# A change to a kernel

A Trainium2 kernel in Tile for eight cores. Each change is traced through the code before it is run; then its result is given, and at the end why.

## The inputs

From the reference program:

~~~python
kernel_name = 'mk_seq_postln_d1_jaxref_r8_5f2724'
_drawn_inputs = setup_float32
def setup_float32(seed: int=0):
    np.random.seed(seed)
    _w = jnp.asarray
    def _L0_attn_setup():
        import jax, jax.numpy as jnp
        import numpy as np
        D_MODEL = 128
        N_HEADS = 16
        HEAD_DIM = D_MODEL // N_HEADS
        key = jax.random.key(0)
        ks = jax.random.split(key, 5)
        x = jax.random.normal(ks[0], (2, 256, D_MODEL), dtype=jnp.float32)
        s_in = 1.0 / np.sqrt(D_MODEL)
        qkv_w = jax.random.uniform(ks[1], (3 * D_MODEL, D_MODEL), jnp.float32, -s_in, s_in)
        qkv_b = jax.random.uniform(ks[2], (3 * D_MODEL,), jnp.float32, -s_in, s_in)
        out_w = jax.random.uniform(ks[3], (D_MODEL, D_MODEL), jnp.float32, -s_in, s_in)
        out_b = jax.random.uniform(ks[4], (D_MODEL,), jnp.float32, -s_in, s_in)
        return {'x': x, 'qkv_w': qkv_w, 'qkv_b': qkv_b, 'out_w': out_w, 'out_b': out_b}
    _L0_attn_in = _L0_attn_setup()
    def _L0_ffn_setup():
        import jax, jax.numpy as jnp
        import numpy as np
        E = 8
        TOPK = 2
        def _moe_forward(x, Wg, W1, W2, W3):
            B, S, D = x.shape
            xt = x.reshape(-1, D)
            T = xt.shape[0]
            logits = xt @ Wg.T
            scores = jax.nn.softmax(logits, axis=-1)
            w, idx = jax.lax.top_k(scores, TOPK)
            w = w / (w.sum(axis=-1, keepdims=True) + 1e-20)
            cw = jnp.zeros((T, E), xt.dtype).at[jnp.arange(T)[:, None], idx].add(w)
            h = jax.nn.silu(jnp.einsum('td,ehd->teh', xt, W1)) * jnp.einsum('td,ehd->teh', xt, W3)
            out = jnp.einsum('teh,edh->ted', h, W2)
            y = jnp.einsum('te,ted->td', cw, out)
            return y.reshape(B, S, D)
        key = jax.random.key(0)
        k0, k1, k2, k3, k4 = jax.random.split(key, 5)
        B, S, D, H = (1, 256, 128, 352)
        scale = 0.02
        x = jax.random.normal(k0, (B, S, D), jnp.float32)
        Wg = jax.random.normal(k1, (E, D), jnp.float32) * scale
        W1 = jax.random.normal(k2, (E, H, D), jnp.float32) * scale
        W2 = jax.random.normal(k3, (E, D, H), jnp.float32) * scale
        W3 = jax.random.normal(k4, (E, H, D), jnp.float32) * scale
        return {'x': x, 'Wg': Wg, 'W1': W1, 'W2': W2, 'W3': W3}
    _L0_ffn_in = _L0_ffn_setup()
    _d = {'L0_attn_x': _L0_attn_in['x'], 'L0_attn_qkv_w': _L0_attn_in['qkv_w'], 'L0_attn_qkv_b': _L0_attn_in['qkv_b'], 'L0_attn_out_w': _L0_attn_in['out_w'], 'L0_attn_out_b': _L0_attn_in['out_b'], 'L0_ffn_Wg': _L0_ffn_in['Wg'], 'L0_ffn_W1': _L0_ffn_in['W1'], 'L0_ffn_W2': _L0_ffn_in['W2'], 'L0_ffn_W3': _L0_ffn_in['W3']}
    _x0 = _d['L0_attn_x']
    _d['L0_attn_x'] = jax.random.normal(jax.random.fold_in(jax.random.key(0), 1), (32, 256, 128), dtype=_x0.dtype)
    del _x0
    return _d
def setup_float32(seed=0):
    import zlib
    import numpy as np
    out = dict(_drawn_inputs(seed))
    spreads = {}
    factors = {'L0_ffn_Wg': 8.0, 'L0_ffn_W1': 8.0, 'L0_ffn_W2': 8.0, 'L0_ffn_W3': 8.0}
    for name, (base, spread) in spreads.items():
        noise = np.random.default_rng([zlib.crc32(name.encode()), seed]).standard_normal(out[name].shape)
        drawn = base * np.exp(spread * noise) if base else spread * noise
        out[name] = jnp.asarray(drawn.astype(out[name].dtype))
    for name, factor in factors.items():
        out[name] = (out[name] * factor).astype(out[name].dtype)
    return out
def setup_inputs():
    return {k: jnp.asarray(v).astype(jnp.bfloat16) for k, v in setup_float32(0).items()}
~~~

## The kernel

This version passes the check below.

~~~python
import numpy as np
import ml_dtypes
import concourse.bass as bass
from concourse import mybir
from contextlib import ExitStack
F32 = mybir.dt.float32
BF = mybir.dt.bfloat16
I32 = mybir.dt.int32
U32 = mybir.dt.uint32
ACT = mybir.ActivationFunctionType
ALU = mybir.AluOpType
AX = mybir.AxisListType
ET = mybir.EngineType
NB = 4
S = 256
T = NB * S
D = 128
H = 16
E = 8
HID = 352
NF = E * HID // 128
SCALE = 1.0 / float(np.sqrt(8.0))
SAFE = 60.0
NS = 5
PATHB = (1, 4, 6, 9)
YLAG = 4
EPS = 1e-5
def input_shard_spec():
    return {"L0_attn_x": (("core_a", "core_b", "hbm"), None, None)}
def _consts():
    p = np.arange(128)
    cf = np.zeros((128, 48), np.float32)
    for j in range(4):
        cf[:, j] = (p % 32) // 8 == j
        cf[:, 4 + j] = ((p % 32) // 8 == (j + 1) % 4) & (p % 8 == 0)
    cf[:, 8] = EPS
    cf[:, 16:32] = (p[:, None] // 8 == np.arange(16)[None, :])
    cf[:, 32:40] = np.arange(8)[None, :]
    cf[:, 40:48] = np.arange(8)[None, :]
    cb = np.zeros((128, 256), np.float32)
    cb[:, :128] = np.eye(128)
    cb[:, 128:] = np.eye(128) - 1.0 / 128
    neg = np.where(p[None, :] > p[:, None], np.float32(-3e38), np.float32(0)).astype(np.float32)
    return cf, cb.astype(ml_dtypes.bfloat16), neg
def kernel(tc, ins, outs):
    nc = tc.nc
    with ExitStack() as es:
        _body(tc, nc, es, ins, outs[0])
def _body(tc, nc, es, ins, out):
    x = ins["L0_attn_x"][:, :, :].flatten_outer_dims()
    cf_np, cb_np, neg_np = _consts()
    cf_d = nc.inline_tensor(cf_np, name="cf_d")
    cb_d = nc.inline_tensor(cb_np, name="cb_d")
    neg_d = nc.inline_tensor(neg_np, name="neg_d")
    sb = es.enter_context(tc.tile_pool(name="sb", bufs=1))
    wk = es.enter_context(tc.tile_pool(name="wk", bufs=2))
    psm = es.enter_context(tc.tile_pool(name="psm", bufs=1, space=bass.MemoryType.PSUM))
    psa_cm = tc.tile_pool(name="psa", bufs=2, space=bass.MemoryType.PSUM)
    psa = psa_cm.__enter__()
    def big():
        return psa.tile([128, 2, 512], F32, name="big", tag="big", bufs=2)
    turn = [0, 0, True]
    def slot(tag, i, shape, dt):
        turn[i] += 1
        if turn[2] and turn[i] % 2 == 0:
            return psa.tile(shape, dt, name=tag + "b", tag=tag + "b", bufs=1)
        return psm.tile(shape, dt, name=tag, tag=tag, bufs=1)
    def misc(shape, dt=F32):
        return slot("misc", 0, shape, dt)
    def acc(shape):
        return slot("acc", 1, shape, F32)
    kept = {}
    def pt(name, b, shape, dt):
        if (name, b) not in kept:
            kept[name, b] = sb.tile(shape, dt, name="%s%d" % (name, b))
        return kept[name, b]
    xT = sb.tile([128, T], BF, name="xT")
    qkvn = sb.tile([128, 3, 128], BF, name="qkvn")
    cb = sb.tile([128, 256], BF, name="cb")
    cf = sb.tile([128, 48], F32, name="cf")
    bqkv = sb.tile([128, 3], BF, name="bqkv")
    wo = sb.tile([128, 128], BF, name="wo")
    wg = sb.tile([8, 128], BF, name="wg")
    bo = sb.tile([128, 1], BF, name="bo")
    w1t = sb.tile([128, E * HID], BF, name="w1t")
    w3t = sb.tile([128, E * HID], BF, name="w3t")
    w2n = sb.tile([128, E, HID], BF, name="w2n")
    w2t = sb.tile([128, NF, 128], BF, name="w2t")
    neg = sb.tile([128, 128], F32, name="neg")
    nc.sync.dma_start_transpose(xT[:, None, :], x)
    nc.scalar.dma_start(out=cb[:], in_=cb_d[:, :])
    nc.scalar.dma_start(out=qkvn[:], in_=ins["L0_attn_qkv_w"][:, :].rearrange("(c p) d -> p c d", p=128))
    nc.gpsimd.dma_start(out=cf[:], in_=cf_d[:, :])
    nc.gpsimd.dma_start(out=bqkv[:], in_=ins["L0_attn_qkv_b"][:].rearrange("(c p) -> p c", p=128))
    nc.sync.dma_start(out=wo[:], in_=ins["L0_attn_out_w"][:, :])
    nc.sync.dma_start(out=wg[:], in_=ins["L0_ffn_Wg"][:, :])
    nc.sync.dma_start(out=bo[:], in_=ins["L0_attn_out_b"][:].rearrange("(p c) -> p c", c=1))
    nc.sync.dma_start_transpose(w1t[:, None, :], ins["L0_ffn_W1"][:, :, :].flatten_outer_dims())
    nc.sync.dma_start_transpose(w3t[:, None, :], ins["L0_ffn_W3"][:, :, :].flatten_outer_dims())
    nc.sync.dma_start(out=w2n[:], in_=ins["L0_ffn_W2"][:, :, :].rearrange("e d h -> d e h"))
    nc.sync.dma_start(out=neg[:], in_=neg_d[:, :])
    nc.sync.dma_start_transpose(w2t[:], w2n[:].rearrange("d e h -> d (e h)"))
    ident = cb[:, 0:128]
    QK = sb.tile([128, NB, 2, S], BF, name="QK")
    Qp = sb.tile([128, 4, T], BF, name="Qp")
    SQ = sb.tile([128, NB, 2, S], BF, name="SQ")
    CG = sb.tile([128, 144], BF, name="CG")
    WO2 = sb.tile([128, 144], BF, name="WO2")
    brow = sb.tile([1, 144], BF, name="brow")
    flag = sb.tile([1, 1], I32, name="flag")
    qkvT = sb.tile([128, 3, 128], BF, name="qkvT")
    warm = sb.tile([1, 8], F32, name="warm")
    dummy = sb.tile([128, 512], BF, name="dummy")
    ones1 = sb.tile([1, 128], BF, name="ones1")
    VV = sb.tile([128, 4 * NB, 8, 18], BF, name="VV")
    mask = sb.tile([128, 64], BF, name="mask")
    nmask = sb.tile([128, 64], BF, name="nmask")
    hsum = sb.tile([128, 32], BF, name="hsum")
    identf = sb.tile([128, 128], F32, name="identf")
    mhalf = sb.tile([128, 2, 1], F32, name="mhalf")
    def setup():
        nc.vector.memset(warm[:], 0.0)
        nc.scalar.activation(warm[:], warm[:], ACT.Exp)
        nc.vector.memset(dummy[:], 0.0)
        nc.vector.memset(ones1[:], 1.0)
        nc.vector.memset(mhalf[:], -0.5)
        nc.gpsimd.memset(mask[:], 3e38)
        nc.gpsimd.memset(nmask[:], 0.0)
        for hf in (slice(0, 64), slice(64, 128)):
            nc.gpsimd.affine_select(out=nmask[hf, :], in_=nmask[hf, :], pattern=[[1, 64]], base=0, channel_multiplier=-1, compare_op=ALU.is_ge, fill=-3e38)
            nc.gpsimd.affine_select(out=mask[hf, :], in_=mask[hf, :], pattern=[[1, 64]], base=0, channel_multiplier=-1, compare_op=ALU.is_ge, fill=0.0)
        nc.vector.memset(VV[:, 0:4], 0.0)
        nc.vector.memset(VV[0:64, 0:4, :, 8:9], 1.0)
        nc.vector.memset(VV[64:128, 0:4, :, 17:18], 1.0)
        nc.gpsimd.memset(VV[:, 4:16], 0.0)
        nc.gpsimd.memset(VV[0:64, 4:16, :, 8:9], 1.0)
        nc.gpsimd.memset(VV[64:128, 4:16, :, 17:18], 1.0)
        wps = big()
        for i in range(7):
            nc.tensor.matmul(wps[:, 0, :], lhsT=dummy[:, 0:128], rhs=dummy[:], start=True, stop=True)
    def setup2():
        nc.gpsimd.memset(hsum[:], 0.0)
        nc.gpsimd.tensor_copy(out=hsum[:, 0:16], in_=cf[:, 16:32])
        nc.gpsimd.tensor_copy(out=identf[:], in_=ident)
    def prep_w():
        pw = misc([128, 3, 128], BF)
        for c in range(3):
            nc.tensor.transpose(pw[:, c, :], qkvn[:, c, :], ident)
        nc.vector.tensor_copy(out=qkvT[:], in_=pw[:])
    held = {}
    def qk_pe(b):
        for w in range(2):
            pq = held["qk", b, w] = misc([128, S])
            nc.tensor.matmul(pq[:], lhsT=qkvT[:, w, :], rhs=xT[:, b * S:b * S + S], start=True, stop=True)
    def qk_cp(b, w, act=False):
        pq = held.pop(("qk", b, w))
        if act:
            nc.scalar.activation(QK[:, b, w, :], pq[:], ACT.Identity, bias=bqkv[:, w:w + 1])
        else:
            nc.vector.tensor_scalar(out=QK[:, b, w, :], in0=pq[:], scalar1=bqkv[:, w:w + 1], scalar2=None, op0=ALU.add)
    def pad(b, js, eng):
        cs = slice(b * S, b * S + S)
        for j in js:
            eng.tensor_scalar(out=Qp[:, j, cs], in0=QK[:, b, 0, :], scalar1=cf[:, j:j + 1], scalar2=None, op0=ALU.mult)
    def prep_v(b):
        pv = misc([128, 4, 64])
        w0 = qkvT[:, 2, :].rearrange("c (p a d) -> c a p d", a=2, d=8)
        w2 = qkvT[:, 2, :].rearrange("c (g a m) -> c a g m", g=2, a=2)
        for k in range(4):
            c0 = b * S + 64 * k
            for a in range(2):
                nc.tensor.matmul(pv[64 * a:64 * a + 64, k, :], lhsT=xT[:, c0:c0 + 64], rhs=w2[:, a] if k == 2 else w0[:, a], start=True, stop=True)
        for a in range(2):
            nc.vector.tensor_copy(out=VV[64 * a:64 * a + 64, 4 * b:4 * b + 4, :, 9 * a:9 * a + 8],
                                  in_=pv[64 * a:64 * a + 64, :, :].rearrange("p k (h d) -> p k h d", d=8))
    wgT = sb.tile([128, 8], BF, name="wgT")
    def small_w():
        nc.vector.tensor_copy(out=CG[:, 0:128], in_=cb[:, 128:256])
        pw = misc([128, 8], BF)
        nc.tensor.transpose(pw[:], wg[:], cb[0:8, 0:8])
        nc.vector.tensor_copy(out=wgT[:], in_=pw[:])
    def small_w1():
        pg = misc([128, 8])
        nc.tensor.matmul(pg[:], lhsT=cb[:, 128:256], rhs=wgT[:], start=True, stop=True)
        nc.vector.tensor_copy(out=CG[:, 128:136], in_=pg[:])
        nc.vector.tensor_tensor(out=CG[:, 136:144], in0=pg[:], in1=CG[:, 128:136], op=ALU.subtract)
    def small_w2():
        pwo = misc([128, 144])
        nc.tensor.matmul(pwo[:], lhsT=wo[:], rhs=CG[:], start=True, stop=True)
        g2 = sb.tile([128, 144], F32, name="g2")
        nc.vector.tensor_copy(out=g2[:], in_=pwo[:])
        nc.vector.tensor_copy(out=WO2[:, 0:128], in_=g2[:, 0:128])
        nc.vector.tensor_tensor(out=g2[:, 128:136], in0=g2[:, 128:136], in1=g2[:, 136:144], op=ALU.add)
        nc.vector.tensor_copy(out=WO2[:, 128:136], in_=g2[:, 128:136])
        nc.vector.tensor_tensor(out=WO2[:, 136:144], in0=g2[:, 128:136], in1=WO2[:, 128:136], op=ALU.subtract)
    def small_w3():
        pb = misc([1, 144])
        nc.tensor.matmul(pb[:], lhsT=bo[:], rhs=CG[:], start=True, stop=False)
        nc.tensor.matmul(pb[:], lhsT=bqkv[:, 2:3], rhs=WO2[:], start=False, stop=True)
        nc.vector.tensor_copy(out=brow[:], in_=pb[:])
    def bound1(b, eng):
        eng.tensor_tensor(out=SQ[:, b], in0=QK[:, b], in1=QK[:, b], op=ALU.mult)
    nmax = sb.tile([128, 1], F32, name="nmax")
    bmax = sb.tile([1, 1], F32, name="bmax")
    def bound2():
        pn = misc([128, 512])
        for b in range(NB):
            nc.tensor.matmul(pn[32 * b:32 * b + 32, :], lhsT=hsum[:], rhs=SQ[:, b].rearrange("p w q -> p (w q)"), start=True, stop=True)
        nc.vector.tensor_reduce(out=nmax[:], in_=pn[:], axis=AX.X, op=ALU.max)
    def bound3():
        pbd = misc([1, 128])
        nc.tensor.matmul(pbd[:], lhsT=nmax[:], rhs=identf[:], start=True, stop=True)
        nc.vector.tensor_reduce(out=bmax[:], in_=pbd[:], axis=AX.X, op=ALU.max)
        nc.vector.tensor_scalar(out=flag[:], in0=bmax[:], scalar1=SAFE / SCALE, scalar2=None, op0=ALU.is_le)
    def g_s(k, Kp=None):
        b, r = k // NS, k % NS
        jj, gg = r // 2, r % 2
        Sp = big()
        def mm(o, g, j, kt, start):
            rg = slice(32 * g, 32 * g + 32)
            k0 = b * S + 64 * kt
            lhsT = QK[rg, b, 1, 64 * kt:64 * kt + 64] if Kp is None else Kp[rg, j, k0:k0 + 64]
            nc.tensor.matmul(o, lhsT=lhsT, rhs=Qp[rg, j, k0:(b + 1) * S], start=start, stop=True, skip_group_check=True)
        if r == 4:
            for j in range(4):
                for g in (0, 1, 2, 3):
                    mm(Sp[64 * (g % 2):64 * (g % 2) + 64, g // 2, 128 * j:128 * j + 128], g, j, 2, True)
        else:
            for pi in range(2):
                v = Sp[:, pi, :].rearrange("p (u q) -> p u q", u=2)[:, :, 0:64]
                nc.tensor.matmul(v, lhsT=ident, rhs=nmask[:, None, :].to_broadcast([128, 2, 64]), start=True, stop=False, skip_group_check=True)
                nc.tensor.matmul(Sp[:, pi, 448:512], lhsT=ident, rhs=nmask[:], start=False, stop=False, skip_group_check=True)
            for kt, c0 in ((0, 0), (1, 256), (3, 448)):
                for a in range(2):
                    for pi in range(2):
                        mm(Sp[64 * a:64 * a + 64, pi, c0:c0 + S - 64 * kt], 2 * gg + pi, 2 * jj + a, kt, False)
        return Sp
    Ps, Os = {}, {}
    def g_exp(k, Sp):
        P = Ps[k] = wk.tile([128, 2, 512], BF, name="P", tag="P", bufs=4)
        nc.scalar.activation(P[:].rearrange("p i q -> p (i q)"), Sp[:].rearrange("p i q -> p (i q)"), ACT.Exp, scale=SCALE)
    def g_mask(k):
        P = Ps[k]
        if k % NS == 4:
            v = P[:].rearrange("p i (j q) -> p (i j) q", j=4)[:, :, 0:64]
            nc.vector.tensor_tensor(out=v, in0=v, in1=mask[:, None, :].to_broadcast([128, 8, 64]), op=ALU.min)
    def g_av(k):
        b, r = k // NS, k % NS
        jj, gg = r // 2, r % 2
        if r == 0:
            Os[b] = acc([128, 2, 8, 18])
        O, P = Os[b], Ps[k]
        def mm(o, l, v, start=False, stop=False):
            nc.tensor.matmul(o, lhsT=l, rhs=v, start=start, stop=stop, skip_group_check=True)
        if r == 4:
            Oh = O[:, 1].rearrange("p h (a v) -> p (h a) v", a=2)
            for be in range(2):
                for j in range(4):
                    h0 = 8 * be + j
                    mm(Oh[:, h0:h0 + 5:4, :], P[:, be, 128 * j:128 * j + 128], VV[:, 4 * b + 2, 4 * be + j, :], stop=(be == 1 and j == 3))
        else:
            for pi in range(2):
                p = 2 * (2 * gg + pi) + jj
                v = [VV[:, 4 * b + kt, p, :] for kt in range(4)]
                mm(O[:, 0, p, :], P[:, pi, 0:128], v[0], start=(r == 0 and pi == 0))
                mm(O[64:128, 0, p, :], P[:, pi, 256:320], v[1])
                mm(O[:, 1, p, :], P[:, pi, 128:256], v[0])
                mm(O[:, 1, p, :], P[:, pi, 320:448], v[1])
                mm(O[64:128, 1, p, :], P[:, pi, 448:512], v[3])
    onact = set()
    def copy(b, out, in_):
        if b in onact:
            nc.scalar.copy(out=out, in_=in_)
        else:
            nc.vector.tensor_copy(out=out, in_=in_)
    def f_norm(b):
        Ov = Os[b][:].rearrange("p t h (a v) -> p t (h a) v", a=2)
        rec = wk.tile([128, 2, H, 1], F32, name="rec")
        nc.vector.reciprocal(out=rec[:], in_=Ov[:, :, :, 8:9])
        On = pt("On", b, [128, 2, 128], BF)
        nc.vector.tensor_tensor(out=On[:].rearrange("p t (h d) -> p t h d", d=8), in0=Ov[:, :, :, 0:8],
                                in1=rec[:].to_broadcast([128, 2, H, 8]), op=ALU.mult)
    def f_ot(b):
        ps = held["ot", b] = misc([128, 2, 128], BF)
        On = pt("On", b, [128, 2, 128], BF)
        for t in range(2):
            nc.tensor.transpose(ps[:, t, :], On[:, t, :], ident)
    def f_otcp(b):
        copy(b, pt("OT", b, [128, 2, 128], BF)[:], held.pop(("ot", b))[:])
    def f_r(b):
        OT = pt("OT", b, [128, 2, 128], BF)
        R = held["r", b] = misc([128, 2, 144])
        for t in range(2):
            q0 = b * S + t * 128
            nc.tensor.matmul(R[:, t, :], lhsT=OT[:, t, :], rhs=WO2[:], start=True, stop=False)
            nc.tensor.matmul(R[:, t, :], lhsT=xT[:, q0:q0 + 128], rhs=CG[:], start=False, stop=False)
            nc.tensor.matmul(R[:, t, :], lhsT=ones1[:], rhs=brow[:], start=False, stop=True)
    def f_rcp(b):
        copy(b, pt("RS", b, [128, 2, 144], F32)[:], held.pop(("r", b))[:])
    def ln_stats(srcs, mv, rstd):
        st = wk.tile([128, 2, 6], F32, name="st")
        for t in range(2):
            nc.vector.bn_stats(out=st[:, t, :], in_=srcs[t])
        for t in range(2):
            nc.vector.bn_aggr(out=mv[:, t, :], in_=st[:, t, :])
        ve = wk.tile([128, 2, 1], F32, name="ve")
        nc.vector.tensor_scalar(out=ve[:], in0=mv[:, :, 1:2], scalar1=EPS, scalar2=None, op0=ALU.add)
        nc.gpsimd.tensor_tensor(out=rstd[:], in0=ve[:], in1=mhalf[:], op=ALU.pow)
    def f_ln(b):
        RS = pt("RS", b, [128, 2, 144], F32)
        mv, rstd = pt("mv", b, [128, 2, 2], F32), pt("rstd", b, [128, 2, 1], F32)
        ln_stats([RS[:, t, 0:128] for t in range(2)], mv, rstd)
    def f_x1(b):
        RS = pt("RS", b, [128, 2, 144], F32)
        mv, rstd = pt("mv", b, [128, 2, 2], F32), pt("rstd", b, [128, 2, 1], F32)
        x1 = pt("x1", b, [128, 2, 128], BF)
        for t in range(2):
            nc.vector.tensor_scalar(out=x1[:, t, :], in0=RS[:, t, 0:128], scalar1=mv[:, t, 0:1], scalar2=rstd[:, t, :], op0=ALU.subtract, op1=ALU.mult)
    def f_x1t(b):
        px = held["x1t", b] = misc([128, 2, 128], BF)
        for t in range(2):
            nc.tensor.transpose(px[:, t, :], pt("x1", b, [128, 2, 128], BF)[:, t, :], ident)
    def f_x1tcp(b):
        copy(b, pt("x1T", b, [128, 256], BF)[:], held.pop(("x1t", b))[:].rearrange("p t q -> p (t q)"))
    def f_gate(b):
        RS, rstd = pt("RS", b, [128, 2, 144], F32), pt("rstd", b, [128, 2, 1], F32)
        L = pt("L", b, [128, 2, 8], F32)
        nc.vector.tensor_tensor(out=L[:], in0=RS[:, :, 128:136], in1=RS[:, :, 136:144], op=ALU.add)
        m8 = wk.tile([128, 2, 8], F32, name="m8")
        for t in range(2):
            nc.vector.max(out=m8[:, t, :], in_=L[:, t, :])
        top = pt("top", b, [128, 2, 8], F32)
        rest = wk.tile([128, 2, 8], F32, name="rest")
        mk = pt("mk", b, [128, 2, 8], F32)
        nc.vector.memset(top[:], 3e38)
        nc.vector.tensor_copy(out=top[:, :, 0:2], in_=m8[:, :, 0:2])
        for t in range(2):
            nc.vector.match_replace(out=rest[:, t, :], in_to_replace=top[:, t, :], in_values=L[:, t, :], imm_value=-3e38)
        nc.vector.tensor_tensor(out=mk[:], in0=rest[:], in1=L[:], op=ALU.not_equal)
        nc.vector.tensor_tensor(out=L[:], in0=L[:], in1=m8[:, :, 0:1].to_broadcast([128, 2, 8]), op=ALU.subtract)
        nc.vector.tensor_tensor(out=L[:], in0=L[:], in1=rstd[:].to_broadcast([128, 2, 8]), op=ALU.mult)
    def f_ex(b):
        ex = pt("ex", b, [128, 2, 8], F32)
        nc.scalar.activation(ex[:], pt("L", b, [128, 2, 8], F32)[:], ACT.Exp if b < 2 else ACT.Tanh, scale=1.0 if b < 2 else 0.5)
    def f_cw(b):
        mk, ex = pt("mk", b, [128, 2, 8], F32), pt("ex", b, [128, 2, 8], F32)
        if b >= 2:
            den = wk.tile([128, 2, 8], F32, name="den")
            nc.vector.tensor_scalar(out=den[:], in0=ex[:], scalar1=-1.0, scalar2=1.0, op0=ALU.mult, op1=ALU.add)
            nc.vector.reciprocal(out=den[:], in_=den[:])
            nc.vector.scalar_tensor_tensor(out=ex[:], in0=ex[:], scalar=1.0, in1=den[:], op0=ALU.add, op1=ALU.mult)
        sm = wk.tile([128, 2, 1], F32, name="sm")
        s2 = wk.tile([128, 2, 1], F32, name="s2")
        exm = wk.tile([128, 2, 8], F32, name="exm")
        nc.vector.tensor_tensor(out=exm[:], in0=ex[:], in1=mk[:], op=ALU.mult)
        nc.vector.tensor_reduce(out=sm[:], in_=ex[:], axis=AX.X, op=ALU.add)
        nc.vector.tensor_reduce(out=s2[:], in_=exm[:], axis=AX.X, op=ALU.add)
        nc.vector.scalar_tensor_tensor(out=s2[:], in0=sm[:], scalar=1e-20, in1=s2[:], op0=ALU.mult, op1=ALU.add)
        nc.vector.reciprocal(out=s2[:], in_=s2[:])
        nc.vector.tensor_tensor(out=pt("cw", b, [128, 2, 8], BF)[:], in0=exm[:], in1=s2[:].to_broadcast([128, 2, 8]), op=ALU.mult)
    cwds = [nc.dram_tensor("cwd%d" % b, [16, 128], BF) for b in range(NB)]
    def f_cwt(b):
        pc = misc([16, 128], BF)
        nc.tensor.transpose(pc[:], pt("cw", b, [128, 2, 8], BF)[:].rearrange("p t e -> p (t e)"), ident)
        cwT = pt("cwT", b, [16, 128], BF)
        nc.vector.tensor_copy(out=cwT[:], in_=pc[:])
        nc.sync.dma_start(out=cwds[b][:, :], in_=cwT[:])
        CW = pt("CW", b, [128, 2, 8, 128], BF)
        nc.sync.dma_start(out=CW[:], in_=cwds[b][:, :].rearrange("(o t e) q -> o t e q", o=1, t=2).to_broadcast([128, 2, 8, 128]))
    def f_xe(b, e0, ne, eng):
        xe, CW, x1T = pt("xe", b, [128, 2, 8, 128], BF), pt("CW", b, [128, 2, 8, 128], BF), pt("x1T", b, [128, 256], BF)
        for t in range(2):
            eng.tensor_tensor(out=xe[:, t, e0:e0 + ne], in0=CW[:, t, e0:e0 + ne], in1=x1T[:, None, 128 * t:128 * t + 128].to_broadcast([128, ne, 128]), op=ALU.mult)
    hTs, Ys = {}, {}
    def m_h(n, hh):
        b, u = n // 11, n % 11
        x1T, xe = kept["x1T", b], kept["xe", b]
        HH = hh.tile([128, 2, 512], F32, name="HH", tag="HH", bufs=3)
        for s in range(2):
            f0 = (2 * u + s) * 128
            nc.tensor.matmul(HH[:, 0, s * 256:s * 256 + 256], lhsT=w1t[:, f0:f0 + 128], rhs=x1T[:], start=True, stop=True)
        for s in range(2):
            f0 = (2 * u + s) * 128
            for lo, w in _pieces(f0):
                e = (f0 + lo) // HID
                nc.tensor.matmul(HH[lo:lo + w, 1, s * 256:s * 256 + 256], lhsT=w3t[:, f0 + lo:f0 + lo + w], rhs=xe[:, :, e, :], start=True, stop=True)
        sl = wk.tile([128, 512], BF, name="sl", tag="sl", bufs=4)
        nc.scalar.activation(sl[:], HH[:, 0, :], ACT.Silu)
        hT = hTs[n] = wk.tile([128, 2, 256], BF, name="hT", tag="hT", bufs=10)
        h = hT[:].rearrange("p s q -> p (s q)")
        if u in PATHB and n < 11 * NB - 2:
            h3 = wk.tile([128, 512], BF, name="h3", tag="h3", bufs=3)
            nc.scalar.copy(out=h3[:], in_=HH[:, 1, :])
            nc.gpsimd.tensor_tensor(out=h, in0=h3[:], in1=sl[:], op=ALU.mult)
        else:
            nc.vector.tensor_tensor(out=h, in0=HH[:, 1, :], in1=sl[:], op=ALU.mult)
    def m_y(n):
        b, u = n // 11, n % 11
        if u == 0:
            Ys[b] = acc([128, 2, 128])
            for t in range(2):
                nc.tensor.matmul(Ys[b][:, t, :], lhsT=kept["x1T", b][:, t::2], rhs=ident, start=(t == 0), stop=False, skip_group_check=True)
        for s in range(2):
            k = 2 * u + s
            for t in range(2):
                nc.tensor.matmul(Ys[b][:, t, :], lhsT=hTs[n][:, s, t::2], rhs=w2t[:, k, :], start=False, stop=(k == NF - 1 and t == 1), skip_group_check=True)
    everys = [sb.tile([128, 8, 256], BF, name="every%d" % b) for b in range(NB)]
    def fin(b):
        Y = Ys[b]
        mv, rstd = pt("mv2", b, [128, 2, 2], F32), pt("rstd2", b, [128, 2, 1], F32)
        ln_stats([Y[:, t, :] for t in range(2)], mv, rstd)
    def fin2(b, cc):
        Y = Ys[b]
        mv, rstd = pt("mv2", b, [128, 2, 2], F32), pt("rstd2", b, [128, 2, 1], F32)
        y = wk.tile([128, 2, 128], BF, name="y", tag="y", bufs=4)
        for t in range(2):
            nc.vector.tensor_scalar(out=y[:, t, :], in0=Y[:, t, :], scalar1=mv[:, t, 0:1], scalar2=rstd[:, t, :], op0=ALU.subtract, op1=ALU.mult)
        cc.remote_dma_broadcast_einops(everys[b][:], y[:].rearrange("p t d -> p (t d)"), remote_sem=cc.sems[b], repeat="R p f -> S p R f")
        cc.wait_inc(cc.sems[b], 16, acquire=[everys[b][:]])
    def store(b):
        nc.sync.dma_start(out=out[:, :, :].rearrange("(r b) (p t) d -> b p r (t d)", b=NB, t=2)[b], in_=everys[b][:])
    tasks = {}
    replay = []
    NG = NS * NB
    MS = NG + 2
    def due(step, f, *a, redo=False):
        tasks.setdefault(step, []).append((f, a))
        if redo:
            replay.append((f, a))
    due(0, setup2)
    due(0, prep_v, 0)
    due(0, qk_pe, 1)
    due(1, qk_cp, 1, 0)
    due(1, qk_cp, 1, 1)
    due(1, pad, 1, range(4), nc.gpsimd)
    due(1, bound1, 0, nc.gpsimd)
    due(2, small_w)
    due(3, small_w1)
    due(3, prep_v, 1)
    due(4, qk_pe, 2)
    due(4, qk_cp, 2, 0)
    due(4, pad, 2, range(4), nc.gpsimd)
    due(5, qk_cp, 2, 1)
    due(5, small_w2)
    due(5, bound1, 1, nc.gpsimd)
    due(6, small_w3)
    due(7, f_norm, 0)
    due(7, prep_v, 2)
    due(8, f_ot, 0, redo=True)
    due(8, f_otcp, 0, redo=True)
    due(8, bound1, 2, nc.gpsimd)
    due(9, f_r, 0, redo=True)
    due(9, f_rcp, 0, redo=True)
    due(9, f_ln, 0, redo=True)
    due(9, qk_pe, 3)
    due(9, qk_cp, 3, 0)
    due(9, qk_cp, 3, 1)
    due(9, pad, 3, range(4), nc.gpsimd)
    due(10, f_x1, 0, redo=True)
    due(10, f_gate, 0, redo=True)
    due(11, f_ex, 0, redo=True)
    due(11, f_x1t, 0, redo=True)
    due(11, f_x1tcp, 0, redo=True)
    due(12, f_norm, 1)
    due(12, f_cw, 0, redo=True)
    due(13, f_cwt, 0, redo=True)
    due(13, bound1, 3, nc.gpsimd)
    due(14, prep_v, 3)
    due(15, f_ot, 1, redo=True)
    due(15, f_otcp, 1, redo=True)
    due(16, bound2)
    due(17, f_norm, 2)
    due(17, f_r, 1, redo=True)
    due(17, f_rcp, 1, redo=True)
    due(17, f_ln, 1, redo=True)
    due(18, bound3)
    due(19, f_x1, 1, redo=True)
    due(19, f_gate, 1, redo=True)
    due(20, f_ex, 1, redo=True)
    due(20, f_x1t, 1, redo=True)
    due(20, f_x1tcp, 1, redo=True)
    due(21, f_xe, 0, 0, 4, nc.vector, redo=True)
    due(21, f_xe, 0, 4, 4, nc.vector, redo=True)
    due(22, f_norm, 3)
    m0 = MS + 1
    due(m0, f_cw, 1)
    due(m0 + 1, f_cwt, 1)
    for e in range(8):
        due(m0 + 6 + e // 2, f_xe, 1, e, 1, nc.vector if e % 4 == 3 else nc.gpsimd)
    for b in range(2, NB):
        s0 = m0 + 9 * (b - 2)
        due(s0, f_ot, b)
        due(s0 + 1, f_otcp, b)
        due(s0 + 2, f_r, b)
        due(s0 + 3, f_rcp, b)
        due(s0 + 4, f_ln, b)
        due(s0 + 6, f_x1, b)
        due(s0 + 6, f_gate, b)
        due(s0 + 7, f_ex, b)
        due(s0 + 7, f_x1t, b)
        due(s0 + 8, f_x1tcp, b)
        due(s0 + 9, f_cw, b)
        due(s0 + 10, f_cwt, b)
        for e in range(8):
            due(s0 + 15 + e // 2, f_xe, b, e, 1, nc.vector if e % 2 else nc.gpsimd)
    def run(step):
        for f, a in tasks.pop(step, []):
            f(*a)
    with tc.manual_schedule(engines={ET.PE, ET.Activation, ET.Pool, ET.DVE, ET.SP}):
        setup()
        prep_w()
        qk_pe(0)
        qk_cp(0, 1, act=True)
        qk_cp(0, 0)
        pad(0, (0, 1, 2, 3), nc.vector)
        for k in range(NG + 2):
            if k < NG:
                g_exp(k, g_s(k))
            if 1 <= k <= NG:
                g_mask(k - 1)
            if k >= 2:
                g_av(k - 2)
            run(k)
        run(MS)
        rv = nc.values_load(flag[:], engines=[ET.PE, ET.DVE, ET.Pool, ET.Activation, ET.SP], min_val=0, max_val=1,
                            skip_runtime_bounds_check_because="the flag is the result of a comparison, 0 or 1")
        with tc.If(rv < 1):
            with tc.tile_pool(name="tm", bufs=2) as tm:
                Kp = tm.tile([128, 4, T], BF, name="Kp", bufs=1)
                for j in range(4):
                    for b in range(NB):
                        nc.vector.tensor_scalar(out=Kp[:, j, b * S:b * S + S], in0=QK[:, b, 1, :], scalar1=cf[:, j:j + 1], scalar2=cf[:, 4 + j:5 + j], op0=ALU.mult, op1=ALU.add)
                _true_max(nc, tm, big, misc, Qp, Kp, neg, ident)
                for k in range(NG):
                    g_exp(k, g_s(k, Kp))
                    g_mask(k)
                    g_av(k)
                    if k % NS == NS - 1:
                        f_norm(k // NS)
                for f, a in replay:
                    f(*a)
        psa_cm.__exit__(None, None, None)
        turn[2] = False
        onact.update((1, 2, 3))
        hh = es.enter_context(tc.tile_pool(name="psh", bufs=3, space=bass.MemoryType.PSUM, reuse_waits="tile"))
        ydone, hold = 0, 0
        nsteps = 11 * NB
        with tc.collective(replica_groups=[list(range(8))], shared_outs=[e[:] for e in everys], sems=NB) as cc:
            n = 0
            while ydone < nsteps or tasks:
                if n < nsteps:
                    m_h(n, hh)
                for i in range(2):
                    if n < hold:
                        break
                    if ydone < nsteps and (ydone <= n - YLAG or n >= nsteps):
                        m_y(ydone)
                        ydone += 1
                        if ydone % 11 == 0:
                            b = ydone // 11 - 1
                            fin(b)
                            if b == NB - 1:
                                fin2(b, cc)
                                store(b)
                            else:
                                due(m0 + n + 2, fin2, b, cc)
                                due(m0 + n + 8, store, b)
                            hold = n + 3
                run(m0 + n)
                n += 1
    assert not tasks
def _pieces(f0):
    cut = -f0 % HID
    if cut == 0 or cut >= 128:
        return [(0, 128)]
    if cut == 32:
        return [(0, 32), (32, 32), (64, 64)]
    if cut == 64:
        return [(0, 64), (64, 64)]
    return [(0, 64), (64, 32), (96, 32)]
def _true_max(nc, tm, big, misc, Qp, Kp, neg, ident):
    for b in range(NB):
        for t in range(2):
            q0 = b * S + t * 128
            n = 128 * (t + 1)
            mp = tm.tile([128, 4, 128], BF, name="mp")
            nc.vector.memset(mp[:], 0.0)
            for j in range(4):
                for gg in range(2):
                    Sp = big()
                    for i in range(2):
                        rg = slice(32 * (gg * 2 + i), 32 * (gg * 2 + i) + 32)
                        nc.tensor.matmul(Sp[:, i, 0:n], lhsT=Qp[rg, j, q0:q0 + 128], rhs=Kp[rg, j, b * S:b * S + n], start=True, stop=True)
                    ms = tm.tile([128, 2, 256], F32, name="ms")
                    if t:
                        nc.vector.tensor_copy(out=ms[:, :, 0:128], in_=Sp[:, :, 0:128])
                    nc.vector.tensor_tensor(out=ms[:, :, n - 128:n], in0=Sp[:, :, n - 128:n], in1=neg[:, None, :].to_broadcast([128, 2, 128]), op=ALU.add)
                    mx = tm.tile([128, 2, 1], F32, name="mx")
                    nc.vector.tensor_reduce(out=mx[:], in_=ms[:, :, 0:n], axis=AX.X, op=ALU.max)
                    for i in range(2):
                        r = 32 * (gg * 2 + i) + 8 * ((j + 1) % 4)
                        nc.vector.tensor_scalar(out=mp[:, j, r:r + 1], in0=mx[:, i, :], scalar1=-1.0, scalar2=None, op0=ALU.mult)
            for j in range(4):
                pm = misc([128, 128])
                nc.tensor.matmul(pm[:], lhsT=mp[:, j, :], rhs=ident, start=True, stop=True)
                nc.vector.tensor_tensor(out=Qp[:, j, q0:q0 + 128], in0=pm[:], in1=Qp[:, j, q0:q0 + 128], op=ALU.add)
~~~

## The check

Each version is built for the chip and then run in the instruction-level simulator with its race detector on. The run must end, and the outputs must be finite and agree with the reference within bounds. A version can fail by a data race, a semaphore race, a deadlock, NaN or inf, wrong values, a read of memory that it has not written, or a refusal by the build. The simulator fills memory that was never written with NaN and refuses most reads of bytes that still belong to an earlier tile. Tile gives a tile its slot at its first write; tiles of one tag take their slots in the order in which the code first writes them, while other ready work may be reordered; a deadlock over slots is found when the kernel is built.

## Change 1, to the kernel above

~~~diff
--- before.py
+++ after.py
@@ -122,6 +122,8 @@
         nc.vector.memset(warm[:], 0.0)
         nc.scalar.activation(warm[:], warm[:], ACT.Exp)
         nc.vector.memset(dummy[:], 0.0)
+        for P in Pfull:
+            nc.vector.memset(P[:, 0:64], 0.0)
         nc.vector.memset(ones1[:], 1.0)
         nc.vector.memset(mhalf[:], -0.5)
         nc.gpsimd.memset(mask[:], 3e38)
@@ -135,9 +137,11 @@
         nc.gpsimd.memset(VV[:, 4:16], 0.0)
         nc.gpsimd.memset(VV[0:64, 4:16, :, 8:9], 1.0)
         nc.gpsimd.memset(VV[64:128, 4:16, :, 17:18], 1.0)
-        wps = big()
-        for i in range(7):
-            nc.tensor.matmul(wps[:, 0, :], lhsT=dummy[:, 0:128], rhs=dummy[:], start=True, stop=True)
+        fill(8)
+    def fill(n):
+        wps = misc([128, 512])
+        for i in range(n):
+            nc.tensor.matmul(wps[:], lhsT=dummy[:, 0:128], rhs=dummy[:], start=True, stop=True)
     def setup2():
         nc.gpsimd.memset(hsum[:], 0.0)
         nc.gpsimd.tensor_copy(out=hsum[:, 0:16], in_=cf[:, 16:32])
@@ -163,16 +167,16 @@
         for j in js:
             eng.tensor_scalar(out=Qp[:, j, cs], in0=QK[:, b, 0, :], scalar1=cf[:, j:j + 1], scalar2=None, op0=ALU.mult)
     def prep_v(b):
-        pv = misc([128, 4, 64])
-        w0 = qkvT[:, 2, :].rearrange("c (p a d) -> c a p d", a=2, d=8)
-        w2 = qkvT[:, 2, :].rearrange("c (g a m) -> c a g m", g=2, a=2)
+        pv = misc([128, 4, 128])
         for k in range(4):
             c0 = b * S + 64 * k
-            for a in range(2):
-                nc.tensor.matmul(pv[64 * a:64 * a + 64, k, :], lhsT=xT[:, c0:c0 + 64], rhs=w2[:, a] if k == 2 else w0[:, a], start=True, stop=True)
+            nc.tensor.matmul(pv[:, k, :], lhsT=xT[:, None, c0:c0 + 64].to_broadcast([128, 2, 64]), rhs=qkvT[:, 2, :], start=True, stop=True)
         for a in range(2):
-            nc.vector.tensor_copy(out=VV[64 * a:64 * a + 64, 4 * b:4 * b + 4, :, 9 * a:9 * a + 8],
-                                  in_=pv[64 * a:64 * a + 64, :, :].rearrange("p k (h d) -> p k h d", d=8))
+            src = pv[64 * a:64 * a + 64]
+            dst = VV[64 * a:64 * a + 64, 4 * b:4 * b + 4, :, 9 * a:9 * a + 8]
+            for k0, n in ((0, 2), (3, 1)):
+                nc.vector.tensor_copy(out=dst[:, k0:k0 + n], in_=src[:, k0:k0 + n].rearrange("p k (h a d) -> p k h a d", a=2, d=8)[:, :, :, a, :])
+            nc.vector.tensor_copy(out=dst[:, 2].rearrange("p (g m) d -> p g m d", g=2), in_=src[:, 2].rearrange("p (g a m d) -> p g a m d", g=2, a=2, m=4)[:, :, a])
     wgT = sb.tile([128, 8], BF, name="wgT")
     def small_w():
         nc.vector.tensor_copy(out=CG[:, 0:128], in_=cb[:, 128:256])
@@ -236,13 +240,14 @@
                         mm(Sp[64 * a:64 * a + 64, pi, c0:c0 + S - 64 * kt], 2 * gg + pi, 2 * jj + a, kt, False)
         return Sp
     Ps, Os = {}, {}
+    Pfull = [sb.tile([128, 2048], BF, name="P%d" % i) for i in range(4)]
     def g_exp(k, Sp):
-        P = Ps[k] = wk.tile([128, 2, 512], BF, name="P", tag="P", bufs=4)
-        nc.scalar.activation(P[:].rearrange("p i q -> p (i q)"), Sp[:].rearrange("p i q -> p (i q)"), ACT.Exp, scale=SCALE)
+        P = Ps[k] = Pfull[k % 4][:, 64:1088].rearrange("p (i q) -> p i q", i=2)
+        nc.scalar.activation(Pfull[k % 4][:, 64:1088], Sp[:].rearrange("p i q -> p (i q)"), ACT.Exp, scale=SCALE)
     def g_mask(k):
         P = Ps[k]
         if k % NS == 4:
-            v = P[:].rearrange("p i (j q) -> p (i j) q", j=4)[:, :, 0:64]
+            v = P.rearrange("p i (j q) -> p (i j) q", j=4)[:, :, 0:64]
             nc.vector.tensor_tensor(out=v, in0=v, in1=mask[:, None, :].to_broadcast([128, 8, 64]), op=ALU.min)
     def g_av(k):
         b, r = k // NS, k % NS
@@ -262,11 +267,12 @@
             for pi in range(2):
                 p = 2 * (2 * gg + pi) + jj
                 v = [VV[:, 4 * b + kt, p, :] for kt in range(4)]
+                z = [Pfull[k % 4][:, 0:2 * st].rearrange("p (s q) -> p s q", s=2)[:, :, 0:64] for st in (64 + 512 * pi + 256, 64 + 512 * pi + 448)]
                 mm(O[:, 0, p, :], P[:, pi, 0:128], v[0], start=(r == 0 and pi == 0))
-                mm(O[64:128, 0, p, :], P[:, pi, 256:320], v[1])
+                mm(O[:, 0, p, :], z[0], v[1])
                 mm(O[:, 1, p, :], P[:, pi, 128:256], v[0])
                 mm(O[:, 1, p, :], P[:, pi, 320:448], v[1])
-                mm(O[64:128, 1, p, :], P[:, pi, 448:512], v[3])
+                mm(O[:, 1, p, :], z[1], v[3])
     onact = set()
     def copy(b, out, in_):
         if b in onact:
@@ -432,14 +438,17 @@
     due(0, qk_pe, 1)
     due(1, qk_cp, 1, 0)
     due(1, qk_cp, 1, 1)
-    due(1, pad, 1, range(4), nc.gpsimd)
+    due(1, pad, 1, (0, 1), nc.vector)
     due(1, bound1, 0, nc.gpsimd)
     due(2, small_w)
+    due(1, pad, 1, (2, 3), nc.gpsimd)
+    due(4, pad, 2, (2, 3), nc.gpsimd)
+    due(9, pad, 3, (2, 3), nc.gpsimd)
     due(3, small_w1)
     due(3, prep_v, 1)
     due(4, qk_pe, 2)
     due(4, qk_cp, 2, 0)
-    due(4, pad, 2, range(4), nc.gpsimd)
+    due(4, pad, 2, (0, 1), nc.vector)
     due(5, qk_cp, 2, 1)
     due(5, small_w2)
     due(5, bound1, 1, nc.gpsimd)
@@ -455,7 +464,7 @@
     due(9, qk_pe, 3)
     due(9, qk_cp, 3, 0)
     due(9, qk_cp, 3, 1)
-    due(9, pad, 3, range(4), nc.gpsimd)
+    due(9, pad, 3, (0, 1), nc.vector)
     due(10, f_x1, 0, redo=True)
     due(10, f_gate, 0, redo=True)
     due(11, f_ex, 0, redo=True)
@@ -509,10 +518,12 @@
     with tc.manual_schedule(engines={ET.PE, ET.Activation, ET.Pool, ET.DVE, ET.SP}):
         setup()
         prep_w()
+        fill(2)
         qk_pe(0)
         qk_cp(0, 1, act=True)
         qk_cp(0, 0)
         pad(0, (0, 1, 2, 3), nc.vector)
+        fill(4)
         for k in range(NG + 2):
             if k < NG:
                 g_exp(k, g_s(k))
~~~

### Trace

1. The diff, hunk by hunk.
   - `setup`: new DVE memsets of `P[:, 0:64]` for each tile of `Pfull`.
   - Warm-up: the `big()` tile becomes `fill(8)`, a `misc([128, 512])` tile written by `n` matmuls.
   - `prep_v`: `pv` grows to `[128, 4, 128]`. There is one matmul per `k`, with `xT` broadcast over two column halves, and the copies are split by head layout.
   - `g_exp`/`g_mask`: the rotating `P` tag of `wk` becomes four fixed `sb` tiles `Pfull` of 2048 bf16, with data in columns 64 to 1087.
   - `g_av`: the two half-partition outputs become 128-partition outputs with stationary operands `z[0]` and `z[1]`.
   - Schedule: `pad` for batches 1, 2 and 3 is split, `(0, 1)` on DVE and `(2, 3)` on Pool. The three Pool `due` lines stand together after `due(2, small_w)`.
   - Main body: `fill(2)` after `prep_w`, `fill(4)` after `pad(0, ...)`.

2. Names and first writes of `Pfull`. The list is made in `_body` before `setup()` is called, so the closure finds it. Columns 0:64 are zeroed in `setup`, and columns 64:1088 are written by the Exp in `g_exp`. Does `z` touch columns 1088:2048, which nobody writes? The starts are `64 + 512*pi + 256` = 320 and 832, and `64 + 512*pi + 448` = 512 and 1024. For 1024 the slice is `0:2048`, cut into two blocks of 1024 with `[:, :, 0:64]` kept. That leaves columns 0:64 and 1024:1088, both written. For 320 it leaves 0:64 and 320:384, which is `P[:, 0, 256:320]`. All four cases stay inside written columns.

3. Arithmetic of `z`. Output partitions 0..63 receive zeros times `v[1]` or `v[3]`. `VV` is zeroed and then filled, and the values come from finite inputs, so zeros are added there. Partitions 64..127 receive what the old `O[64:128, ...]` line gave. `O` is 2*8*18*4 = 1152 bytes, within one bank. The single `start` at `r == 0 and pi == 0` is still the first matmul of the group in the bank, and the later ones add or overwrite by bit, as the Trainium skill's PSUM page states. Closed.

4. Reuse of `Pfull[k % 4]`. At trip `k` the Exp of `k` writes the tile that `g_av(k - 4)` read; that call ran in trip `k - 2`, earlier in the code. Tile sees the same tile and orders the write after those reads. For `k = 4` the tile is 0 and its reader `g_av(0)` ran in trip 2. In `g_mask`, `P` is already an access pattern, and `(i j)` merges with steps 512 and 128. Closed.

5. `prep_v`. `pv` is 4*128*4 = 2048 bytes, exactly one bank. Four separate `start=True` groups write disjoint columns and none accumulates across a clear, so the data stays. Stationary columns are 2*64 = 128, so both partition halves hold the same 64 tokens. For k of 0, 1 and 3 the columns are `(h a d)` with `a` fixed, matching the old `w0`. For k = 2 they are `(g a m d)` with `m=4`, landing at head 4g+m, matching `w2`. Both DVE operands have a partition dim plus at most three more, and only one tensor input is in PSUM. Closed.

6. `fill` and slots. `misc` alternates between tags `misc` and `miscb`, one slot each. Setup now takes call 1, `prep_w` 2, `fill(2)` 3, `qk_pe(0)` 4 and 5, `fill(4)` 6. Could a held tile block a later one? Call 6 takes `miscb`, which call 4 had; `qk_cp(0, 0)` has already been issued for it. In the later steps up to `MS` each `held` tile is copied out before its tag's next use: `qk_pe(2)` takes both tags, and `qk_cp(2, 1)` comes first in step 5, before `small_w2`. `wps` is never read, so its release follows its matmuls. No cycle appears. Banks stay 4 for `big` plus `misc`, `miscb`, `acc`, `accb`, which is 8.

7. Space. `Pfull` takes 4*4096 bytes against 4*2048 before, a growth of 8 KiB per partition. The largest holdings are the four weight tiles at 5632 each, `everys` at 16384, and `CW` and `xe` at 32768 together. The total stays far from 208 KiB.

8. Schedule order. `due` does `tasks.setdefault(step, []).append((f, a))`, and `run` executes `for f, a in tasks.pop(step, [])`, so registration order is execution order within a step. Step 1: `qk_cp(1,0)`, `qk_cp(1,1)`, `pad(1,(0,1))`, `bound1(0)`, then `pad(1,(2,3))`. There the reads of `QK[:, 1, 0, :]` follow its write.

9. Step 4. Is `QK[:, 2, 0, :]` written before `due(4, pad, 2, (2, 3), nc.gpsimd)` runs? That line stands above `due(4, qk_pe, 2)` and `due(4, qk_cp, 2, 0)`. The list for step 4 is therefore `pad(2,(2,3))`, `qk_pe(2)`, `qk_cp(2,0)`, `pad(2,(0,1))`. The Pool `tensor_scalar` takes `in0=QK[:, 2, 0, :]`, and the only writer of those bytes is `qk_cp(2, 0)`, traced later. Tile derives dependencies from code order, so it sees the pad as an earlier read and makes the later copy wait for it. This does not become a race; it fixes the wrong order.

10. What the pad reads. `QK` is one `sb` tile with `bufs=1`, whose slot exists since `qk_cp(0, 1, act=True)`. Its batch 2 part is untouched, so the bytes are the simulator's NaN fill and belong to no earlier tile. NaN times the mask column is NaN, written to `Qp[:, 2:4, 512:768]` unless a check stops the run at the read.

11. Does anything overwrite it? `pad(2, (0, 1), nc.vector)` covers only j of 0 and 1. In `_true_max`, `Qp` is added to, not replaced, and that block is conditional. So, unless a check stops the run first, `g_s(12)` (batch 2, `r == 2`, `jj == 1`, with j = 2 and 3) would feed NaN to the scores, and Exp would then give NaN probabilities.

12. Step 9 repeats it. `pad(3,(2,3))` was registered before `qk_pe(3)` and `qk_cp(3, 0)`, so it reads unwritten `QK[:, 3, 0, :]`.

13. Weighing. The order of `due` lines makes the step 4 fault certain on every schedule, and step 9 is a second copy. The root is a read before write; the tile already has its slot and no other tile's bytes are involved. That is expected to surface in the Pool result or downstream; a report that names the unwritten read instead is the nearest alternative. No race, deadlock or build refusal was found ahead of it. The forecast is failure by NaN.

Verdict before the run: it produces NaN or inf (chance of passing: 3 in 100).

### Result

The version was refused by the build.

~~~text
AssertionError: matmul: the stationary operand (lhsT) lowers to [[1024, 128], [0, 2], [1, 64]], which must be a [K, M] pattern with exactly one free dimension (got 3 dims including the partition dim); slice or rearrange lhsT so its free dims merge (the compiler back end: "RHS AP can only have one free dimension")
~~~

## Trying a fix

The message refuses a matmul whose lhsT is [[1024, 128], [0, 2], [1, 64]]. Row step 1024 is xT, and [0, 2] is the to_broadcast of xT[:, None, c0:c0 + 64] that change 1 put in prep_v. A stationary operand may have one free dimension; steps 0 and 1 cannot merge. z in g_av has the same slip: [st, 2], [1, 64] with st 320, 512, 832 or 1024. A repair must make both operands contiguous. Copying tokens twice into xd, and diagonal blocks 4 and 7 of P behind zeroed columns, keeps the 128-partition outputs; restoring half outputs would drop them. The refusal also hid steps 9 and 12: pad(2, (2, 3)) and pad(3, (2, 3)) precede the qk_cp(2, 0) and qk_cp(3, 0) that they read, so both lines move behind them.

~~~diff
--- before.py
+++ after.py
@@ -124,5 +124,5 @@
         nc.vector.memset(dummy[:], 0.0)
         for P in Pfull:
-            nc.vector.memset(P[:, 0:64], 0.0)
+            nc.vector.memset(P[:, 1088:1600], 0.0)
         nc.vector.memset(ones1[:], 1.0)
         nc.vector.memset(mhalf[:], -0.5)
@@ -169,7 +169,9 @@
     def prep_v(b):
         pv = misc([128, 4, 128])
+        xd = wk.tile([128, 4, 128], BF, name="xd")
+        for a in range(2):
+            nc.vector.tensor_copy(out=xd[:, :, 64 * a:64 * a + 64], in_=xT[:, b * S:b * S + S].rearrange("p (k q) -> p k q", k=4))
         for k in range(4):
-            c0 = b * S + 64 * k
-            nc.tensor.matmul(pv[:, k, :], lhsT=xT[:, None, c0:c0 + 64].to_broadcast([128, 2, 64]), rhs=qkvT[:, 2, :], start=True, stop=True)
+            nc.tensor.matmul(pv[:, k, :], lhsT=xd[:, k, :], rhs=qkvT[:, 2, :], start=True, stop=True)
         for a in range(2):
             src = pv[64 * a:64 * a + 64]
@@ -250,4 +252,7 @@
             v = P.rearrange("p i (j q) -> p (i j) q", j=4)[:, :, 0:64]
             nc.vector.tensor_tensor(out=v, in0=v, in1=mask[:, None, :].to_broadcast([128, 8, 64]), op=ALU.min)
+        else:
+            zd = Pfull[k % 4][:, 1088:1600].rearrange("p (i c q) -> p i c q", i=2, c=2)
+            nc.vector.tensor_copy(out=zd[:, :, :, 64:128], in_=P.rearrange("p i (c q) -> p i c q", c=8)[:, :, 4:8:3, :])
     def g_av(k):
         b, r = k // NS, k % NS
@@ -268,5 +273,5 @@
                 p = 2 * (2 * gg + pi) + jj
                 v = [VV[:, 4 * b + kt, p, :] for kt in range(4)]
-                z = [Pfull[k % 4][:, 0:2 * st].rearrange("p (s q) -> p s q", s=2)[:, :, 0:64] for st in (64 + 512 * pi + 256, 64 + 512 * pi + 448)]
+                z = [Pfull[k % 4][:, st:st + 128] for st in (1088 + 256 * pi, 1088 + 256 * pi + 128)]
                 mm(O[:, 0, p, :], P[:, pi, 0:128], v[0], start=(r == 0 and pi == 0))
                 mm(O[:, 0, p, :], z[0], v[1])
@@ -443,6 +448,4 @@
     due(2, small_w)
     due(1, pad, 1, (2, 3), nc.gpsimd)
-    due(4, pad, 2, (2, 3), nc.gpsimd)
-    due(9, pad, 3, (2, 3), nc.gpsimd)
     due(3, small_w1)
     due(3, prep_v, 1)
@@ -450,4 +453,5 @@
     due(4, qk_cp, 2, 0)
     due(4, pad, 2, (0, 1), nc.vector)
+    due(4, pad, 2, (2, 3), nc.gpsimd)
     due(5, qk_cp, 2, 1)
     due(5, small_w2)
@@ -466,4 +470,5 @@
     due(9, qk_cp, 3, 1)
     due(9, pad, 3, (0, 1), nc.vector)
+    due(9, pad, 3, (2, 3), nc.gpsimd)
     due(10, f_x1, 0, redo=True)
     due(10, f_gate, 0, redo=True)
~~~

Every stationary operand now has one contiguous run of 128 columns, and each pad follows its copy of QK. Columns 1088:1600 are zeroed once, and only the upper 64 of each 128 are rewritten, so the zeros last. The xd tiles add 2 KiB per partition. The risks are a pattern with three free dimensions in the new copy, and a second refusal behind the first; neither looks likely. The run should pass. Chance of passing: 86 in 100.

The patched version passed the check.

The run confirms that the patched version builds and passes the check; it was not run on a chip. The patch cures the refused operands. The `xd`, `zd` and `pad` hunks were not tested singly. It keeps the 128-partition outputs, at the price of 8 `xd` copies and 16 `zd` copies on DVE in the main path, for which the matmuls must wait.

"must make both operands contiguous" and "Every stationary operand now has one contiguous run of 128 columns" are false: `hTs[n][:, s, t::2]` steps by 2, and `bo[:]` has one column.

## Why change 1 failed

The message gives the rule: a stationary operand has its partition dim and exactly one free dim. That dim may have a step, as in `hTs[n][:, s, t::2]`, but a block of columns that is repeated, or two blocks with a jump between them, needs a second one. Before the change, `xT[:, c0:c0 + 64]` and `P[:, pi, 256:320]` met the rule as plain slices, and the output slices `64 * a:64 * a + 64` and `64:128` chose the partition half.

On a chip. The build refuses this version, so no program exists and nothing reaches a chip.

The trace in hindsight. Step 5 went wrong. It says "Stationary columns are 2*64 = 128, so both partition halves hold the same 64 tokens" and counts columns, but never the free dims that hold them; the dim count was made only for the DVE copies. Step 3 has the same gap: `z[0]` and `z[1]` were checked for values, never as legal stationary operands. The sign was printed: the stationary operands of the kernel before the change each have one free dim, while some moving ones, such as `xe[:, :, e, :]`, have two. Step 13's "No race, deadlock or build refusal was found ahead of it" falls with that.

Steps 9 to 12 name a second fault that holds by the code, though no run showed it, because the build refused first. The patched version lacks it: both `pad` lines now stand behind the `qk_cp` that writes what they read.

To carry over. When a change gives a plain (not DoubleRow) matmul a broadcast or blocked `lhsT`, write out its step and count pairs and see whether the free dims merge into one, since there the build refuses a stationary operand with more. Counting its columns does not settle that.
